# A change to a kernel

A Trainium2 kernel in raw Bass. Each change is traced through the code before it is run; then its result is given, and at the end why.

## The inputs

From the reference program:

~~~python
kernel_name = 'mk_perceiver_d2_seqx_r8_b15bf7'
~~~

The reference program's inputs, by name, type and shape:

~~~text
x: float32 [1, 64, 128]
ctx_1024: float32 [1, 6272, 128]
L0_xattn_Wq: float32 [128, 128]
L0_xattn_bq: float32 [128]
L0_xattn_Wk: float32 [128, 128]
L0_xattn_bk: float32 [128]
L0_xattn_Wv: float32 [128, 128]
L0_xattn_bv: float32 [128]
L0_xattn_Wo: float32 [128, 128]
L0_xattn_bo: float32 [128]
L0_attn_Wq: float32 [16, 64, 128]
L0_attn_bq: float32 [16, 64]
L0_attn_Wk: float32 [16, 64, 128]
L0_attn_bk: float32 [16, 64]
L0_attn_Wv: float32 [16, 64, 128]
L0_attn_bv: float32 [16, 64]
L0_attn_proj: float32 [1024, 128]
L0_ffn_router_w: float32 [128, 8]
L0_ffn_w1: float32 [8, 128, 128]
L0_ffn_w2: float32 [8, 128, 128]
L0_ffn_shared_gate_up: float32 [128, 256]
L0_ffn_shared_down: float32 [128, 128]
L0_ffn_shared_gate_w: float32 [128, 1]
L1_xattn_Wq: float32 [128, 128]
L1_xattn_bq: float32 [128]
L1_xattn_Wk: float32 [128, 128]
L1_xattn_bk: float32 [128]
L1_xattn_Wv: float32 [128, 128]
L1_xattn_bv: float32 [128]
L1_xattn_Wp: float32 [128, 128]
L1_xattn_bp: float32 [128]
L1_xattn_q_gamma: float32 [8]
L1_xattn_q_beta: float32 [8]
L1_xattn_k_gamma: float32 [8]
L1_xattn_k_beta: float32 [8]
L1_attn_qkv_w: float32 [384, 128]
L1_attn_qkv_b: float32 [384]
L1_attn_proj_w: float32 [128, 128]
L1_attn_proj_b: float32 [128]
L1_ffn_gate_w: float32 [128, 32]
L1_ffn_shared_gate_w: float32 [128, 256]
L1_ffn_shared_up_w: float32 [128, 256]
L1_ffn_shared_down_w: float32 [256, 128]
L1_ffn_routed_gate_w: float32 [32, 128, 256]
L1_ffn_routed_up_w: float32 [32, 128, 256]
L1_ffn_routed_down_w: float32 [32, 256, 128]
~~~

## The kernel

This version passes the check below. Parts that the changes do not touch are left out, as marked.

~~~python
from contextlib import ExitStack
import numpy as np
import concourse.bass as bass
from concourse import mybir
F32 = mybir.dt.float32
F32R = mybir.dt.float32r
U32 = mybir.dt.uint32
ALU = mybir.AluOpType
ACT = mybir.ActivationFunctionType
AX = mybir.AxisListType.X
P = 128
T = 64
D = 128
S = 6272
H = 16
DH = D // H
NG = 4
HG = H // NG
GC = HG * DH
GQ = HG * T
NT = S // P
BT = 4
NB = -(-NT // BT)
CW = BT * P
AUG = DH + 1
SH = 16
SD = 64
NP_ = SH // 2
E0, E1 = 8, 32
F0, F1 = 128, 256
EW = 3 * F1
EPS = 1e-5
XSCALE = DH ** -0.5
QROWS = 3 * GC
COPIES = P // GC
KC = [(0, 2), (2, 4), (4, 7), (7, 10), (10, NB)]
CTX_PIECES = [0, 512, 1536, 3072, 4608, S]
KEYS_AHEAD = 6
KEY_COPIES = (0, 1, 0)
SHIFT_ROWS = (3, 7)
STEPS_OF_GROUP = [[0]] + [[b, b + 1] for b in range(1, NB, 2)]
PROBS = 3
SCORE_BANKS = 3
ACC = 3
def halves(i):
    return [(t, min(t + 2, tiles(i))) for t in range(0, tiles(i), 2)]
def half_no(G, i, h=0):
    return G * HALVES + 2 * i + h
def slot_list():
    out = [("max", 1, 0), ("shift", 0, 0)]
    for g in range(1, NG):
        out += [("max", g, k) for k in range(1, NB)]
        if g + 1 < NG:
            out += [("max", g + 1, 0)]
        out += [("shift", g, 0)]
    return out
SLOTS = slot_list()
EARLY_SLOTS = 2
def slots_of_steps():
    out, at, blocks = [], EARLY_SLOTS, 0
    for g in range(NG):
        for step in STEPS_OF_GROUP:
            blocks += len(step)
            ahead = EARLY_SLOTS + 1 + -(-(NB + 1) * blocks // NB)
            upto = min(len(SLOTS) - (blocks < (NG - 1) * NB), ahead)
            out.append(list(range(at, upto)))
            at = upto
    assert at == len(SLOTS)
    return out
STEP_SLOTS = slots_of_steps()
READS_OF_LAYER = NB + len(SLOTS)
def uses_before(l):
    return l * READS_OF_LAYER + NB
STEPS = 2 * (NB + 1)
DONE = {"out": 4, "ln1": 6, "qk": 10, "v": 14, "probs": 16, "z": 16, "ln2": 18, "ffn": 24, "h": STEPS, "ln3": STEPS}
ACT_DONE = {"ln1": 4, "v": 10, "exp": 10, "ln2": 16, "ffn": 18, "ln3": STEPS}
HI_DONE = {"scores": 3, "z": 5, "h": 9, "y": 11}
def v_schedule(c):
    return range(c // 2 + 2, c // 2 + 3) if c in (-4, -2) else range(max(2, c + 2), min(NB, c + 3))
def v_bank(l, c):
    return 2 + c % 2 if l == 0 else c % 4
def width(c):
    return min(CW, S - c * CW)
def tiles(i):
    return min(BT, NT - i * BT)
HALVES = sum(len(halves(i)) for i in range(NB))
HE_CHUNKS = [(0, 2), (2, 8), (8, 16), (16, 24), (24, E1)]
FIRST = [("wk0", P, D), ("bk0", P, 1)]
EARLY = [("wv0", P, D), ("wq0x3", P, NG * QROWS), ("bq0x3", QROWS, NG), ("wo0", P, D)]
LATE = [("wqa", P, SH * SD), ("wka", P, SH * SD), ("wva", P, SH * SD), ("proja", P, NP_ * D),
        ("bqa", P, NP_), ("bka", P, NP_), ("bva", P, SH),
        ("w1", P, (E0 + 2) * F0), ("w2", P, E0 * D), ("sdown0", P, D), ("router0", P, E0 + 1)]
CONST = [("ident", P, P), ("avg", P, P), ("sel", P, 2 * AUG), ("fold", P, T), ("hmask", QROWS, HG),
         ("headmask", P, H), ("causal", P, T), ("iota", P, E1), ("cos", T, DH), ("sin", T, DH),
         ("qgb", QROWS, 2), ("kgb", P, 2), ("x", T, D)]
ROWS = [("bv0", T, D), ("bo0", T, D), ("bv1", T, D), ("bp1", T, D), ("bproj1", T, D), ("bqkv1", T, 3 * D)]
# ... lines 97 to 99 left out
PACKS = {"first": FIRST, "early": EARLY, "late": LATE, "const": CONST, "rows": ROWS, "small1": SMALL1, "raw1": RAW1, "tail1": TAIL1}
def words(pack):
    return sum(w for _, _, w in PACKS[pack])
NEAR = (3 * S - words("tail1")) // EW
assert (E1 - NEAR) * EW <= words("first") + words("early") + words("late")
def perceiver(nc, ctxT, packs, experts, out):
    with ExitStack() as ctx:
        def sb(name, shape, dt=F32):
            return ctx.enter_context(nc.sbuf_tensor(name, shape, dt))
        def sem(name):
            return ctx.enter_context(nc.semaphore(name))
        ps = ctx.enter_context(nc.psum_tensor("ps", [P, 8, 512], F32))
        arena = sb("arena", [P, 3 * S])
        ctx_sb, khi, klo = arena[:, 0:S], arena[:, S:2 * S], arena[:, 2 * S:3 * S]
        kst = sb("kst", [P, 2, S], F32R)
        qst = sb("qst", [P, NG, GQ], F32R)
        vaug = sb("vaug", [P, NT, H, AUG])
        prob = sb("prob", [P, PROBS, BT * GQ])
# ... lines 118 to 124 left out
        spread = sb("spread", [P, P])
# ... lines 126 to 134 left out
        mx = sb("mx", [P, 2, NB])
        mneg = sb("mneg", [P, 2])
        mhl = sb("mhl", [P, 2, GC])
# ... lines 138 to 143 left out
        view = {}
# ... lines 145 to 153 left out
        ident = view["ident"]
        yT = yT2[:, 0:T]
# ... lines 156 to 158 left out
        q_a, q_b, q_d, q_n = (scratch[:, k * GQ:(k + 1) * GQ] for k in range(4))
# ... lines 160 to 163 left out
        SL = (E0 + 2) // 2
# ... lines 165 to 170 left out
        def expert(e):
            return arena[:, e * EW:(e + 1) * EW] if e < NEAR else w0[:, (e - NEAR) * EW:(e - NEAR + 1) * EW]
# ... lines 173 to 188 left out
        max_made = sem("max_made")
        max_read = sem("max_read")
        shift_cols = sem("shift_cols")
        shift_ready = sem("shift_ready")
        scores_done = sem("scores_done")
        exp_done = sem("exp_done")
# ... lines 195 to 206 left out
        def nth(tag):
            return int(tag[2:]) + 1
        def ev(name):
            if name not in once:
                once[name] = sem(name)
            return once[name]
        block = ctx.enter_context(nc.Block())
        @block.sync
        def _(sp):
            def load(pack):
                t, at = base[pack]
                rmax = max(r for _, r, _ in PACKS[pack])
                sp.dma_start(t[0:rmax, at:at + words(pack)], packs[pack][0:rmax, :]).then_inc(in_pack[pack], 16)
            def stack(l, g, k):
                G = NG * l + g
                b0, b1 = KC[k]
                a, b = b0 * CW, min(b1 * CW, S)
                sp.wait_ge(k_split, l * NB + min(b1, NB))
                if G >= 2:
                    sp.wait_ge(scores_done, half_no(G - 2, 0) + min(2 * b1, HALVES))
                else:
                    sp.wait_ge(ones_set, G + 1)
                for c, low in enumerate(KEY_COPIES):
                    sp.dma_start(kst[c:P:COPIES, G % 2, a:b].bitcast(F32),
                                 (klo if low else khi)[g * GC:(g + 1) * GC, a:b]).then_inc(in_stack[G % 2][k], 16)
            def load_experts(i, e0, e1):
                t, at = (arena, e0 * EW) if e0 < NEAR else (w0, (e0 - NEAR) * EW)
                sp.dma_start(t[:, at:at + (e1 - e0) * EW], experts[:, e0 * EW:e1 * EW]).then_inc(in_exp[i], 16)
            def ctx_piece(i):
                a, b = CTX_PIECES[i], CTX_PIECES[i + 1]
                sp.dma_start(ctx_sb[:, a:b], ctxT[:, a:b]).then_inc(in_ctx[i], 16)
            load("first")
            for i in range(len(in_ctx)):
# ... lines 240 to 276 left out
        def _(pool):
            cols = kst[:, 0, :].bitcast(F32)
            nc.gpsimd.memset(cols[:, 0:2 * S // 3], 1.0)
            pool.wait_ge(ln_y, 1)
            nc.gpsimd.memset(cols[:, 2 * S // 3:S], 1.0).then_inc(ones_set, 1)
            pool.wait_ge(ones_set, 1)
            nc.gpsimd.memset(vaug[:, :, :, DH], 1.0).then_inc(v_ones, 1)
            pool.wait_ge(v_ones, 1)
            pool.wait_ge(q_ready, 1)
            nc.gpsimd.memset(kst[:, 1, :].bitcast(F32), 1.0).then_inc(ones_set, 1)
            pool.wait_ge(ones_set, 2)
            pool.wait_ge(av_done, NG * NB)
            nc.gpsimd.memset(flat[:, 0:1024], 0.0).then_inc(ev("qbd_zero"), 1)
            pool.wait_ge(ev("qbd_zero"), 1)
            nc.gpsimd.memset(qst[0:GC, :, :].bitcast(F32), 0.0).then_inc(ev("shift_zero"), 1)
            pool.wait_ge(ev("shift_zero"), 1)
            for c in range(NB):
                a, b = c * CW, c * CW + width(c)
                pool.wait_ge(k_rstd, c + 1)
                nc.gpsimd.tensor_tensor(klo[:, a:b], klo[:, a:b], khi[:, a:b], ALU.mult).then_inc(k_scaled, 1)
        @block.scalar
        def _(act):
            n = [0]
            def link(ins):
                n[0] += 1
                ins.then_inc(act_step, 1)
                act.wait_ge(act_step, n[0])
            act.dma_start(consts[:, :], packs["const"]).then_inc(in_pack["const"], 16)
            nc.scalar.preload_act_table_set("natural_log_exp_and_others")
            def v_out(l, c):
                k = tiles(c)
                act.wait_ge(v_proj, l * NB + c + 1)
                nc.scalar.activation(vaug[:, BT * c:BT * c + k, :, 0:DH],
                                     ps[:, v_bank(l, c), 0:k * D].rearrange("p (t h d) -> p t h d", t=k, h=H),
                                     ACT.Copy).then_inc(v_set, 1)
            def keys0(c):
                a, b = c * CW, c * CW + width(c)
                act.wait_ge(k_proj, c + 1)
                nc.scalar.activation(khi[:, a:b].bitcast(F32R), ps[:, c % 2, 0:width(c)], ACT.Identity,
                                     bias=view["bk0"]).then_inc(k_full, 1)
            key_step = [0]
            def keys_until(n):
                for step in range(key_step[0], n):
# ... lines 320 to 327 left out
                    if step % 2 and c >= 1:
                        v = (c - 1) % 2
                        a, b = (c - 1) * CW, (c - 1) * CW + width(c - 1)
                        act.wait_ge(k_var, c)
                        link(nc.scalar.activation(khi[:, a:b], ps[:, 2 + v, 0:b - a], ACT.Ln, bias=eps_col[:, 0:1]))
                        nc.scalar.activation(khi[:, a:b], khi[:, a:b], ACT.Exp, scale=-0.5).then_inc(k_rstd, 1)
                    key_step[0] = step + 1
            def exps(l):
                for g in range(NG):
                    for i in range(NB):
                        G = NG * l + g
                        B = G * NB + i
                        if B >= PROBS:
                            act.wait_ge(av_done, B - PROBS + 1)
                        for h, (t0, t1) in enumerate(halves(i)):
                            n = half_no(G, i, h)
                            act.wait_ge(scores_done, n + 1)
                            nc.scalar.activation(prob[:, B % PROBS, t0 * GQ:t1 * GQ],
                                                 ps[:, n % SCORE_BANKS, 0:(t1 - t0) * GQ],
                                                 ACT.Exp, scale=XSCALE).then_inc(exp_done, 1)
            def norm_std(tag):
                act.wait_ge(ln_var, nth(tag))
                link(nc.scalar.activation(lnv[:, 0:1], mv[:, 1:2], ACT.Ln, bias=eps_col[0:T, 0:1]))
                nc.scalar.activation(rstd[:, 0:1], lnv[:, 0:1], ACT.Exp, scale=-0.5).then_inc(ln_std, 1)
            act.wait_ge(ev("eps_set"), 1)
            norm_std("ln0")
            act.wait_ge(in_pack["first"], 16)
            for c in range(-KEYS_AHEAD, NB):
                if c + KEYS_AHEAD < NB:
# ... lines 357 to 413 left out
        def _(dve):
            n = [0]
            def link(ins):
                n[0] += 1
                ins.then_inc(dve_step, 1)
                dve.wait_ge(dve_step, n[0])
            V = nc.vector
            def norm(tag, copies=1):
                link(V.bn_stats(st6[:, :], x))
                V.bn_aggr(mv[:, :], st6[:, :]).then_inc(ln_var, 1)
                dve.wait_ge(ln_var, nth(tag))
                dve.wait_ge(ln_std, nth(tag))
                V.tensor_scalar(y[:, :], x, mv[:, 0:1], rstd[:, 0:1], ALU.subtract, ALU.mult).then_inc(ln_y, 1)
                dve.wait_ge(ln_ps, nth(tag))
                V.tensor_copy(yT2[:, 0:copies * T].rearrange("p (c t) -> p c t", t=T),
                              ps[:, 7, 0:T].unsqueeze(1).to_broadcast([P, copies, T])).then_inc(ln_yT, 1)
            def stack_queries(rows):
                V.tensor_copy(q_b.bitcast(F32R), rows)
                link(V.tensor_scalar(q_a, rows, qsel[:, 2:3], None, ALU.mult))
                for h in range(HG):
                    r = slice(h * GC, (h + 1) * GC)
                    last = V.scalar_tensor_tensor(qst[r, :, h * T:(h + 1) * T], q_b[r, :].rearrange("p (g q) -> p g q", g=NG),
                                                  qsel[r, COPIES:COPIES + 1], q_a[r, :].rearrange("p (g q) -> p g q", g=NG),
                                                  ALU.mult, ALU.add)
                last.then_inc(q_ready, 1)
            def max_pair(n, k):
                dve.wait_ge(max_made, n + 1)
                b0 = 4 + 2 * (n % 2)
                V.tensor_reduce(mx[:, :, k], ps[:, b0:b0 + 2, 0:width(k)], AX, ALU.max).then_inc(max_read, 1)
                if k == NB - 1:
                    shift(n + 1)
            def max_slot(l, s):
                kind, g, k = SLOTS[s]
                n = uses_before(l) + s
                if kind == "max":
                    max_pair(n, k)
                    return
                dve.wait_ge(max_made, n + 1)
                V.tensor_tensor(qst[0:GC, g, :], ps[0:GC, 4 + 2 * (n % 2), 0:GQ], qst[0:GC, g, :].bitcast(F32),
                                ALU.add).then_inc(shift_ready, 1)
                dve.wait_ge(shift_ready, NG * l + g + 1)
                dve.sem_inc(max_read, 1)
            def shift(reads):
                dve.wait_ge(max_read, reads)
                link(V.tensor_reduce(mneg[:, :], mx[:, :, :], AX, ALU.max))
                link(V.tensor_scalar(mneg[:, :], mneg[:, :], -1.0, None, ALU.mult))
                hi, lo = (mhl[:, :, r] for r in SHIFT_ROWS)
                link(V.tensor_copy(hi.bitcast(F32R), mneg[:, :]))
                V.tensor_tensor(lo.bitcast(F32R), mneg[:, :], hi, ALU.subtract).then_inc(shift_cols, 1)
            def copy_acc(G):
                dve.wait_ge(av_done, NB * (G + 1))
                if G >= 1:
                    dve.wait_ge(o_ready, G)
                V.tensor_copy(avsb[:, :], ps[:, ACC, 0:GQ]).then_inc(acc_copied, 1)
            key_step = [0]
            def keys_until(n):
                for c in range(key_step[0], min(n, NB)):
                    a, b = c * CW, c * CW + width(c)
                    dve.wait_ge(k_scaled, c + 1)
                    V.tensor_scalar(khi[:, a:b].bitcast(F32R), klo[:, a:b], view["kgb"][:, 1:2], None,
                                    ALU.add).then_inc(k_full, 1)
                    dve.wait_ge(k_full, NB + c + 1)
                    V.scalar_tensor_tensor(klo[:, a:b], klo[:, a:b], view["kgb"][:, 1:2], khi[:, a:b],
                                           ALU.add, ALU.subtract).then_inc(k_split, 1)
                    key_step[0] = c + 1
            def split(c):
                a, b = c * CW, c * CW + width(c)
                dve.wait_ge(k_full, c + 1)
                V.scalar_tensor_tensor(klo[:, a:b], ps[:, c % 2, 0:width(c)], view["bk0"], khi[:, a:b],
                                       ALU.add, ALU.subtract).then_inc(k_split, 1)
            def cross(l):
                G0 = NG * l
                for k in range(NB):
                    if l == 0 and k + KEYS_AHEAD < NB:
                        split(k + KEYS_AHEAD)
                    max_pair(l * READS_OF_LAYER + k, k)
                for s in range(EARLY_SLOTS):
                    max_slot(l, s)
                for n, slots in enumerate(STEP_SLOTS):
                    g, j = divmod(n, len(STEPS_OF_GROUP))
                    for s in slots:
                        max_slot(l, s)
                    if j == 0 and g >= 1:
                        copy_acc(G0 + g - 1)
                    if l == 0 and g == NG - 1 and j == 1:
                        dve.wait_ge(ev("l1_wkps"), 1)
                        V.tensor_copy(wk1c[:, :], ps[:, 7, 0:D])
                        V.tensor_copy(bk1c[:, :], ps[:, 7, D:D + 1])
                        V.tensor_tensor(bk1g[:, :], ps[:, 7, D:D + 1], view["kgb"][:, 0:1], ALU.mult)
                        V.tensor_copy(bq1c[:, :], ps[:, 7, D + 1:D + 2])
                        V.tensor_copy(qgb1[0:QROWS, :], view["qgb"])
                        V.tensor_copy(qgb1[QROWS:P, :], ps[QROWS:P, 7, D + 2:D + 4]).then_inc(ev("l1_wk"), 1)
                        dve.wait_ge(ev("l1_wqps"), 1)
                        V.tensor_copy(wq1c[:, :], ps[:, 5, 0:D]).then_inc(ev("l1_weights"), 1)
                copy_acc(G0 + NG - 1)
            def cross_out(l, bv, bo, tag):
                dve.wait_ge(o_ready, NG * (l + 1))
                o = ps[0:T, ACC, GQ:GQ + H * AUG].rearrange("p (h a) -> p h a", a=AUG)
                link(V.reciprocal(stat[0:T, 0:H], o[:, :, DH]))
                att = y[:, :].rearrange("p (h a) -> p h a", a=DH)
                link(V.tensor_tensor(att, o[:, :, 0:DH], stat[0:T, 0:H].unsqueeze(2).to_broadcast([T, H, DH]), ALU.mult))
                V.tensor_tensor(y[:, :], y[:, :], bv, ALU.add).then_inc(ev(f"{tag}_att"), 1)
                link(V.tensor_tensor(x, x, bo, ALU.add))
                dve.wait_ge(ev(f"{tag}_attps"), 1)
                V.tensor_copy(attT[:, :], ps[:, 6, 0:T]).then_inc(ev(f"{tag}_attT"), 1)
                dve.wait_ge(ev(f"{tag}_proj"), 1)
                link(V.tensor_tensor(x, ps[0:T, 6, 128:256], x, ALU.add))
            def shifted_scores(tag):
                s3 = sa_s[:].rearrange("p (j k) -> p j k", k=T)
                scores3 = ps[:, 6, :].rearrange("p (j k) -> p j k", k=T)
                dve.wait_ge(ev(f"{tag}_scores"), 1)
                link(V.tensor_reduce(stat[:, 0:8], scores3, AX, ALU.max))
                V.tensor_tensor(s3, scores3, stat[:, 0:8].unsqueeze(2).to_broadcast([P, 8, T]),
                                ALU.subtract).then_inc(ev(f"{tag}_shifted"), 1)
            def turned(tag, half):
                dve.wait_ge(ev(f"{tag}_pT"), half + 1)
                V.tensor_copy(sa_pT[0:T, half * 512:(half + 1) * 512], ps[0:T, 4 + half, :]).then_inc(ev(f"{tag}_pTs"), 1)
# ... lines 531 to 537 left out
            V.tensor_copy(spread.rearrange("p (j c) -> p j c", c=COPIES),
                          q_n[:, 0:GC].unsqueeze(2).to_broadcast([P, GC, COPIES])).then_inc(ev("spread"), 1)
            link(V.tensor_tensor(qsel[:, COPIES:], qsel[:, 0:1], qsel[:, 1:2], ALU.add))
            link(V.tensor_tensor(qsel[:, COPIES:], qsel[:, COPIES:], qsel[:, 2:3], ALU.subtract))
            norm("ln0")
            dve.wait_ge(in_pack["first"], 16)
            split(0)
            dve.wait_ge(in_pack["early"], 16)
            dve.wait_ge(ev("q0_ps"), 1)
            link(V.tensor_copy(q_n[:, T:T + 1], ps[:, 6, T:T + 1]))
            for g in range(NG):
                r = slice(g * GC, (g + 1) * GC)
                last = V.tensor_scalar(q_d[r, g * T:(g + 1) * T], ps[r, 6, 0:T], q_n[r, T:T + 1], None, ALU.add)
            last.then_inc(ev("q0_n"), 1)
            dve.wait_ge(ev("q0_rows"), 1)
            stack_queries(ps[:, 6, GQ:2 * GQ])
            for c in range(1, KEYS_AHEAD):
                split(c)
            cross(0)
# ... lines 557 to 629 left out
                r = slice(g * GC, (g + 1) * GC)
                last = V.tensor_scalar(q_d[r, g * T:(g + 1) * T], q_n[r, 0:T], qgb1[r, 0:1], qgb1[r, 1:2], ALU.mult, ALU.add)
            last.then_inc(ev("q1_n"), 1)
            dve.wait_ge(ev("shift_zero"), 1)
            dve.wait_ge(ev("q1_rows"), 1)
            stack_queries(ps[:, 6, GQ:2 * GQ])
            cross(1)
# ... lines 637 to 699 left out
            EC = 8
# ... lines 701 to 725 left out
        def _(pe):
            mm = nc.tensor.matmul
            def one(out_, lhsT, rhs, start=True, stop=True):
                return mm(out_, lhsT, rhs, start=start, stop=stop, skip_group_check=True)
            key_step = [0]
            def keys_until(n):
                for step in range(key_step[0], n):
                    c = step // 2
                    if step % 2 == 0 and c < NB:
                        key_chunk(1, c, wk1c[:, :])
                    if step % 2 and c >= 1:
                        var_chunk(c - 1)
                    key_step[0] = step + 1
            def yT_of(tag):
                pe.wait_ge(ln_y, nth(tag))
                nc.tensor.transpose(ps[:, 7, 0:T], y[:, :], ident[0:T, 0:T]).then_inc(ln_ps, 1)
                pe.wait_ge(ln_yT, nth(tag))
            def key_chunk(l, c, w):
                a, b = c * CW, c * CW + width(c)
                if l == 0:
                    for i in range(len(in_ctx)):
                        if CTX_PIECES[i] <= a < CTX_PIECES[i + 1]:
                            pe.wait_ge(in_ctx[i], 16)
                if c >= 2:
                    pe.wait_ge(k_split if l == 0 else k_sq, c - 1)
                one(ps[:, c % 2, 0:width(c)], w, ctx_sb[:, a:b]).then_inc(k_proj, 1)
            def var_chunk(c):
                a, b = c * CW, c * CW + width(c)
                pe.wait_ge(k_sq, c + 1)
                if c >= 2:
                    pe.wait_ge(k_rstd, c - 1)
                one(ps[:, 2 + c % 2, 0:width(c)], view["avg"], khi[:, a:b]).then_inc(k_var, 1)
            def v_chunk(l, c, w):
                ring = 2 if l == 0 else 4
                if c >= ring:
                    pe.wait_ge(v_set, l * NB + c + 1 - ring)
                for t in range(tiles(c)):
                    a = (BT * c + t) * P
                    last = one(ps[:, v_bank(l, c), t * D:(t + 1) * D], ctx_sb[:, a:a + P], w)
                last.then_inc(v_proj, 1)
            def stack_there(G, k):
                for j, (b0, b1) in enumerate(KC):
                    if b0 == k:
                        pe.wait_ge(in_stack[G % 2][j], 48 * (G // 2 + 1))
            def max_pair(n, G, k):
                stack_there(G, k)
                if n >= 2:
                    pe.wait_ge(max_read, n - 1)
                a, b = k * CW, k * CW + width(k)
                for p in range(2):
                    r = slice(p * P // 2, (p + 1) * P // 2)
                    last = one(ps[:, 4 + 2 * (n % 2) + p, 0:width(k)], qst[r, G % NG, p * P:(p + 1) * P], kst[r, G % 2, a:b])
                last.then_inc(max_made, 1)
            def max_slot(l, s):
                kind, g, k = SLOTS[s]
                n = uses_before(l) + s
                if kind == "max":
                    max_pair(n, NG * l + g, k)
                    return
                pe.wait_ge(shift_cols, NG * l + g + 1)
                pe.wait_ge(max_read, n - 1)
                for p in range(2):
                    last = one(ps[0:GC, 4 + 2 * (n % 2), p * P:(p + 1) * P], mhl[:, p, :], ident)
                last.then_inc(max_made, 1)
            def scores(G, i):
                if i == 0:
                    pe.wait_ge(shift_ready, G + 1)
                for h, (t0, t1) in enumerate(halves(i)):
                    n = half_no(G, i, h)
                    if n % (NG * HALVES) >= SCORE_BANKS:
                        pe.wait_ge(exp_done, n - SCORE_BANKS + 1)
                    for t in range(t0, t1):
                        a = (BT * i + t) * P
                        last = one(ps[:, n % SCORE_BANKS, (t - t0) * GQ:(t - t0 + 1) * GQ], kst[:, G % 2, a:a + P],
                                   qst[:, G % NG, :])
                    last.then_inc(scores_done, 1)
            def weighted(G, i):
                B = NB * G + i
                g = G % NG
                pe.wait_ge(exp_done, half_no(G, i) + len(halves(i)))
                if i == 0 and G >= 1:
                    pe.wait_ge(acc_copied, G)
                for p in range(2):
                    for t in range(tiles(i)):
                        h = HG * g + 2 * p
                        last = one(ps[32 * t:32 * t + 2 * AUG, ACC, p * P:(p + 1) * P],
                                   vaug[:, BT * i + t, h:h + 2, :].rearrange("p h a -> p (h a)"),
                                   prob[:, B % PROBS, t * GQ + p * P:t * GQ + (p + 1) * P],
                                   start=(i == 0 and p == 0), stop=(i == NB - 1))
                last.then_inc(av_done, 1)
            def gather(G):
                g = G % NG
                pe.wait_ge(acc_copied, G + 1)
                for h in range(HG):
                    c = GQ + (HG * g + h) * AUG
                    last = one(ps[0:T, ACC, c:c + AUG], avsb[:, h * T:(h + 1) * T],
                               view["sel"][:, (h % 2) * AUG:(h % 2 + 1) * AUG], start=False)
                last.then_inc(o_ready, 1)
            def cross(l):
                G0 = NG * l
                for s in range(EARLY_SLOTS):
                    max_slot(l, s)
                before = []
                for n, slots in enumerate(STEP_SLOTS):
                    g, j = divmod(n, len(STEPS_OF_GROUP))
                    here = [(G0 + g, i) for i in STEPS_OF_GROUP[j]]
                    left = list(slots)
                    for G, i in here:
                        scores(G, i)
                        if left:
                            max_slot(l, left.pop(0))
                    for s in left:
                        max_slot(l, s)
                    for G, i in before:
                        weighted(G, i)
                    if j == 1 and g >= 1:
                        gather(G0 + g - 1)
                    if l == 0 and g == NG - 1 and j == 1:
                        pe.wait_ge(in_pack["raw1"], 16)
                        pe.wait_ge(max_read, READS_OF_LAYER)
                        one(ps[:, 7, 0:D], view["wk1"], view["cen"])
                        one(ps[:, 7, D:D + 1], view["cen"], view["bk1"])
                        for q in range(NG):
                            one(ps[q * GC:(q + 1) * GC, 7, D + 1:D + 2], view["cen"][0:QROWS, 0:GC], view["bq1x3"][:, q:q + 1])
                        one(ps[QROWS:P, 7, D + 2:D + 4], ident[0:QROWS, 0:GC], view["qgb"]).then_inc(ev("l1_wkps"), 1)
                        one(ps[:, 5, 0:D], view["wq1"], view["cen"]).then_inc(ev("l1_wqps"), 1)
                    before = here
                for G, i in before:
                    weighted(G, i)
                gather(G0 + NG - 1)
            def cross_out(w, tag):
                pe.wait_ge(ev(f"{tag}_att"), 1)
                nc.tensor.transpose(ps[:, 6, 0:T], y[:, :], ident[0:T, 0:T]).then_inc(ev(f"{tag}_attps"), 1)
                pe.wait_ge(ev(f"{tag}_attT"), 1)
                one(ps[0:T, 6, 128:256], attT[:, :], w).then_inc(ev(f"{tag}_proj"), 1)
            def causal_mask():
                one(ps[:, 6, :], ident, view["causal"].unsqueeze(1).to_broadcast([P, 8, T]), stop=False)
            def turn_probs(tag, ready, steps=0):
                pe.wait_ge(ev(ready), 1)
                for j in range(8):
                    last = nc.tensor.transpose(ps[0:T, 4 + j // 4, (j % 4) * P:(j % 4 + 1) * P], sa_s[:, j * T:(j + 1) * T], ident)
                    if j % 4 == 3:
                        last.then_inc(ev(f"{tag}_pT"), 1)
                keys_until(steps)
                pe.wait_ge(ev(f"{tag}_pTs"), 2)
# ... lines 871 to 874 left out
            pe.wait_ge(in_pack["early"], 16)
            for g in range(NG):
                r = slice(g * GC, (g + 1) * GC)
                one(ps[r, 6, 0:T], view["wq0x3"][:, g * QROWS:g * QROWS + GC], yT[:, :])
            for g in range(NG):
                r = slice(g * GC, (g + 1) * GC)
                last = one(ps[r, 6, T:T + 1], ident[0:QROWS, 0:GC], view["bq0x3"][:, g:g + 1])
            last.then_inc(ev("q0_ps"), 1)
            for c in range(-KEYS_AHEAD, NB):
                if 0 < c + KEYS_AHEAD < NB:
                    key_chunk(0, c + KEYS_AHEAD, view["wk0"])
                if c == 1 - KEYS_AHEAD:
                    pe.wait_ge(ev("q0_n"), 1)
                    pe.wait_ge(ev("spread"), 1)
                    one(ps[:, 6, GQ:2 * GQ], spread[:, :], q_d).then_inc(ev("q0_rows"), 1)
                if c == 0:
                    pe.wait_ge(q_ready, 1)
                if c >= 0:
                    max_pair(c, 0, c)
                for v in v_schedule(c):
                    v_chunk(0, v, view["wv0"])
            pe.wait_ge(v_set, NB)
# ... lines 897 to 960 left out
            yT_of("ln3")
            one(ps[:, 6, 0:T], wq1c[:, :], yT[:, :]).then_inc(ev("q1_ps"), 1)
            pe.wait_ge(k_rstd, NB)
            v_chunk(1, 2, view["wv1"])
            pe.wait_ge(ev("q1_sq"), 1)
            one(ps[:, 6, T:2 * T], view["avg"], q_n[:, 0:T]).then_inc(ev("q1_var"), 1)
            v_chunk(1, 3, view["wv1"])
            pe.wait_ge(ev("q1_n"), 1)
            one(ps[:, 6, GQ:2 * GQ], spread[:, :], q_d).then_inc(ev("q1_rows"), 1)
            pe.wait_ge(q_ready, 2)
            for c in range(NB):
                max_pair(READS_OF_LAYER + c, NG, c)
                for v in range(4 + (NB - 4) * c // NB, 4 + (NB - 4) * (c + 1) // NB):
                    v_chunk(1, v, view["wv1"])
            pe.wait_ge(v_set, 2 * NB)
            cross(1)
            cross_out(view["wp1"], "x1")
            yT_of("ln4")
            pe.wait_ge(in_pack["tail1"], 16)
            one(ps[0:T, 4, 0:2 * D], yT[:, :], view["wqkv1"][:, 0:2 * D]).then_inc(ev("sa1_qkps"), 1)
            one(ps[0:T, 5, 0:D], yT[:, :], view["wqkv1"][:, 2 * D:3 * D]).then_inc(ev("sa1_vps"), 1)
            causal_mask()
            pe.wait_ge(ev("sa1_rope"), 1)
# ... lines 984 to 1039 left out
def _constants():
    c = {}
    head = np.arange(P) // DH
    same = (head[:, None] == head[None, :]).astype(np.float32) / DH
# ... lines 1044 to 1047 left out
    c["cen3"] = np.concatenate([np.tile(cen[:, g * GC:(g + 1) * GC], (1, 3)) for g in range(NG)], axis=1)
# ... lines 1049 to 1055 left out
    c["iota"] = np.tile(np.arange(E1, dtype=np.float32), (P, 1))
# ... lines 1057 to 1063 left out
def _blocks(w, n):
    return w.reshape(n, P, -1).transpose(1, 0, 2).reshape(P, -1)
def _layout(i):
    a = dict(_constants())
    rep = lambda v: np.broadcast_to(v[None, :], (T, v.shape[0]))
    g3 = lambda w: np.concatenate([np.tile(w[:, g * GC:(g + 1) * GC], (1, 3)) for g in range(NG)], axis=1)
    b3 = lambda b: np.tile(b.reshape(NG, GC).T, (3, 1))
# ... lines 1071 to 1077 left out
    a["bva"] = np.tile(i["L0_attn_bv"].T, (2, 1))
# ... lines 1079 to 1090 left out
    gb = np.stack([np.tile(i["L1_xattn_q_gamma"], H), np.tile(i["L1_xattn_q_beta"], H)], axis=1)
    a["qgb"] = gb[:QROWS]
    a["kgb"] = np.stack([np.tile(i["L1_xattn_k_gamma"], H), np.tile(i["L1_xattn_k_beta"], H)], axis=1)
# ... lines 1094 to 1100 left out
        at = 0
# ... lines 1102 to 1110 left out
def kernel(**inputs):
    import concourse.bacc as _bacc
    from concourse.bass_utils import run_bass_kernel_spmd as _run
    i = {k: np.asarray(v) for k, v in inputs.items()}
    ctxT, packs, experts = _layout(i)
    arrays = {"in_ctxT": ctxT, "in_experts": experts, **{"in_" + n: a for n, a in packs.items()}}
    nc = _bacc.Bacc("TRN2", target_bir_lowering=False, num_devices=1)
    aps = {n: nc.dram_tensor(n, a.shape, mybir.dt.from_np(a.dtype), kind="ExternalInput").ap() for n, a in arrays.items()}
    out = nc.dram_tensor("out", (T, D), F32, kind="ExternalOutput").ap()
    perceiver(nc, aps["in_ctxT"], {n: aps["in_" + n] for n in packs}, aps["in_experts"], out)
    r = _run(nc, [arrays], core_ids=[0])
    return r.results[0]["out"].reshape(1, T, D)
~~~

## The check

Each version is built for the chip and then run in the instruction-level simulator with its race detector on. The run must end, and the outputs must be finite and agree with the reference within bounds. A version can fail by a data race, a semaphore race, a deadlock, NaN or inf, wrong values, a read of memory that it has not written, or a refusal by the build. The simulator fills memory that was never written with NaN and refuses most reads of bytes that still belong to an earlier tile.

## Change 1, to the kernel above

~~~diff
--- before.py
+++ after.py
@@ -38,52 +38,42 @@
 KEYS_AHEAD = 6
 KEY_COPIES = (0, 1, 0)
 SHIFT_ROWS = (3, 7)
+HALF = P // 2
 STEPS_OF_GROUP = [[0]] + [[b, b + 1] for b in range(1, NB, 2)]
 PROBS = 3
-SCORE_BANKS = 3
-ACC = 3
-def halves(i):
-    return [(t, min(t + 2, tiles(i))) for t in range(0, tiles(i), 2)]
-def half_no(G, i, h=0):
-    return G * HALVES + 2 * i + h
-def slot_list():
-    out = [("max", 1, 0), ("shift", 0, 0)]
-    for g in range(1, NG):
-        out += [("max", g, k) for k in range(1, NB)]
-        if g + 1 < NG:
-            out += [("max", g + 1, 0)]
-        out += [("shift", g, 0)]
-    return out
-SLOTS = slot_list()
-EARLY_SLOTS = 2
-def slots_of_steps():
-    out, at, blocks = [], EARLY_SLOTS, 0
-    for g in range(NG):
-        for step in STEPS_OF_GROUP:
-            blocks += len(step)
-            ahead = EARLY_SLOTS + 1 + -(-(NB + 1) * blocks // NB)
-            upto = min(len(SLOTS) - (blocks < (NG - 1) * NB), ahead)
-            out.append(list(range(at, upto)))
-            at = upto
-    assert at == len(SLOTS)
-    return out
-STEP_SLOTS = slots_of_steps()
-READS_OF_LAYER = NB + len(SLOTS)
-def uses_before(l):
-    return l * READS_OF_LAYER + NB
+MAX_BANKS = (4, 5, 7)
+ACC = 6
+def slots_of_group(g):
+    if g + 1 == NG:
+        return [None] * 2 * len(STEPS_OF_GROUP)
+    out = [("max", g + 1, k) for k in range(2, NB)]
+    out += [("max", g + 2, 0), ("max", g + 2, 1)] if g + 2 < NG else [None, None]
+    return out + [("shift", g + 1, 0)]
+EARLY_SLOTS = [("max", 1, 0), ("max", 1, 1), ("shift", 0, 0)]
+SLOTS = EARLY_SLOTS + [slot for g in range(NG) for slot in slots_of_group(g)]
+def uses(slots):
+    return sum(2 if slot[0] == "max" else 1 for slot in slots if slot)
+USES_OF_LAYER = 2 * NB + uses(SLOTS)
+def slot_no(l, s):
+    made = NB + sum(1 for slot in SLOTS[:s] if slot)
+    of_layer = NB + sum(1 for slot in SLOTS if slot)
+    return l * of_layer + made, l * USES_OF_LAYER + 2 * NB + uses(SLOTS[:s])
+def chunk_no(l, k):
+    return slot_no(l, 0)[0] - NB + k, l * USES_OF_LAYER + 2 * k
 STEPS = 2 * (NB + 1)
 DONE = {"out": 4, "ln1": 6, "qk": 10, "v": 14, "probs": 16, "z": 16, "ln2": 18, "ffn": 24, "h": STEPS, "ln3": STEPS}
 ACT_DONE = {"ln1": 4, "v": 10, "exp": 10, "ln2": 16, "ffn": 18, "ln3": STEPS}
 HI_DONE = {"scores": 3, "z": 5, "h": 9, "y": 11}
 def v_schedule(c):
-    return range(c // 2 + 2, c // 2 + 3) if c in (-4, -2) else range(max(2, c + 2), min(NB, c + 3))
+    done = [0, 0, 1, 1, 2, 2] + [2 + min(6, -(-2 * n // 3)) + max(0, 3 * (n - 8) // 4) for n in range(NB)] + [NB]
+    at = c + KEYS_AHEAD
+    return range(done[at - 1] if at else 0, done[at] if c + 1 < NB else NB)
 def v_bank(l, c):
     return 2 + c % 2 if l == 0 else c % 4
 def width(c):
     return min(CW, S - c * CW)
 def tiles(i):
     return min(BT, NT - i * BT)
-HALVES = sum(len(halves(i)) for i in range(NB))
 HE_CHUNKS = [(0, 2), (2, 8), (8, 16), (16, 24), (24, E1)]
 FIRST = [("wk0", P, D), ("bk0", P, 1)]
 EARLY = [("wv0", P, D), ("wq0x3", P, NG * QROWS), ("bq0x3", QROWS, NG), ("wo0", P, D)]
@@ -223,7 +213,7 @@
                 a, b = b0 * CW, min(b1 * CW, S)
                 sp.wait_ge(k_split, l * NB + min(b1, NB))
                 if G >= 2:
-                    sp.wait_ge(scores_done, half_no(G - 2, 0) + min(2 * b1, HALVES))
+                    sp.wait_ge(scores_done, NB * (G - 2) + b1)
                 else:
                     sp.wait_ge(ones_set, G + 1)
                 for c, low in enumerate(KEY_COPIES):
@@ -288,8 +278,10 @@
             pool.wait_ge(av_done, NG * NB)
             nc.gpsimd.memset(flat[:, 0:1024], 0.0).then_inc(ev("qbd_zero"), 1)
             pool.wait_ge(ev("qbd_zero"), 1)
-            nc.gpsimd.memset(qst[0:GC, :, :].bitcast(F32), 0.0).then_inc(ev("shift_zero"), 1)
-            pool.wait_ge(ev("shift_zero"), 1)
+            for p in range(2):
+                nc.gpsimd.memset(qst[p * HALF:p * HALF + GC, :, p * P + T:(p + 1) * P].bitcast(F32),
+                                 0.0).then_inc(ev("shift_zero"), 1)
+                pool.wait_ge(ev("shift_zero"), p + 1)
             for c in range(NB):
                 a, b = c * CW, c * CW + width(c)
                 pool.wait_ge(k_rstd, c + 1)
@@ -339,12 +331,10 @@
                         B = G * NB + i
                         if B >= PROBS:
                             act.wait_ge(av_done, B - PROBS + 1)
-                        for h, (t0, t1) in enumerate(halves(i)):
-                            n = half_no(G, i, h)
-                            act.wait_ge(scores_done, n + 1)
-                            nc.scalar.activation(prob[:, B % PROBS, t0 * GQ:t1 * GQ],
-                                                 ps[:, n % SCORE_BANKS, 0:(t1 - t0) * GQ],
-                                                 ACT.Exp, scale=XSCALE).then_inc(exp_done, 1)
+                        act.wait_ge(scores_done, B + 1)
+                        b0, w = 2 * (B % 2), tiles(i) * P
+                        nc.scalar.activation(prob[:, B % PROBS, :].rearrange("p (u c) -> p u c", u=2)[:, :, 0:w],
+                                             ps[:, b0:b0 + 2, 0:w], ACT.Exp, scale=XSCALE).then_inc(exp_done, 1)
             def norm_std(tag):
                 act.wait_ge(ln_var, nth(tag))
                 link(nc.scalar.activation(lnv[:, 0:1], mv[:, 1:2], ACT.Ln, bias=eps_col[0:T, 0:1]))
@@ -436,22 +426,26 @@
                                                   qsel[r, COPIES:COPIES + 1], q_a[r, :].rearrange("p (g q) -> p g q", g=NG),
                                                   ALU.mult, ALU.add)
                 last.then_inc(q_ready, 1)
-            def max_pair(n, k):
+            def max_pair(n, u, k):
                 dve.wait_ge(max_made, n + 1)
-                b0 = 4 + 2 * (n % 2)
-                V.tensor_reduce(mx[:, :, k], ps[:, b0:b0 + 2, 0:width(k)], AX, ALU.max).then_inc(max_read, 1)
+                for p in range(2):
+                    V.reduce_max(mx[:, p, k:k + 1], ps[:, MAX_BANKS[(u + p) % 3], 0:width(k)], AX).then_inc(max_read, 1)
                 if k == NB - 1:
-                    shift(n + 1)
+                    shift(u + 2)
             def max_slot(l, s):
+                if SLOTS[s] is None:
+                    return
                 kind, g, k = SLOTS[s]
-                n = uses_before(l) + s
+                n, u = slot_no(l, s)
                 if kind == "max":
-                    max_pair(n, k)
+                    max_pair(n, u, k)
                     return
                 dve.wait_ge(max_made, n + 1)
-                V.tensor_tensor(qst[0:GC, g, :], ps[0:GC, 4 + 2 * (n % 2), 0:GQ], qst[0:GC, g, :].bitcast(F32),
-                                ALU.add).then_inc(shift_ready, 1)
-                dve.wait_ge(shift_ready, NG * l + g + 1)
+                for p in range(2):
+                    r, c = slice(p * HALF, p * HALF + GC), slice(p * P, (p + 1) * P)
+                    V.tensor_tensor(qst[r, g, c], ps[r, MAX_BANKS[u % 3], 0:P], qst[r, g, c].bitcast(F32),
+                                    ALU.add).then_inc(shift_ready, 1)
+                dve.wait_ge(shift_ready, 2 * (NG * l + g + 1))
                 dve.sem_inc(max_read, 1)
             def shift(reads):
                 dve.wait_ge(max_read, reads)
@@ -486,13 +480,13 @@
                 for k in range(NB):
                     if l == 0 and k + KEYS_AHEAD < NB:
                         split(k + KEYS_AHEAD)
-                    max_pair(l * READS_OF_LAYER + k, k)
-                for s in range(EARLY_SLOTS):
+                    max_pair(*chunk_no(l, k), k)
+                for s in range(len(EARLY_SLOTS)):
                     max_slot(l, s)
-                for n, slots in enumerate(STEP_SLOTS):
+                for n in range(NG * len(STEPS_OF_GROUP)):
                     g, j = divmod(n, len(STEPS_OF_GROUP))
-                    for s in slots:
-                        max_slot(l, s)
+                    for s in range(2):
+                        max_slot(l, len(EARLY_SLOTS) + 2 * n + s)
                     if j == 0 and g >= 1:
                         copy_acc(G0 + g - 1)
                     if l == 0 and g == NG - 1 and j == 1:
@@ -544,13 +538,13 @@
             split(0)
             dve.wait_ge(in_pack["early"], 16)
             dve.wait_ge(ev("q0_ps"), 1)
-            link(V.tensor_copy(q_n[:, T:T + 1], ps[:, 6, T:T + 1]))
+            link(V.tensor_copy(q_n[:, T:T + 1], ps[:, 6, GQ + T:GQ + T + 1]))
             for g in range(NG):
                 r = slice(g * GC, (g + 1) * GC)
-                last = V.tensor_scalar(q_d[r, g * T:(g + 1) * T], ps[r, 6, 0:T], q_n[r, T:T + 1], None, ALU.add)
+                last = V.tensor_scalar(q_d[r, g * T:(g + 1) * T], ps[r, 6, GQ:GQ + T], q_n[r, T:T + 1], None, ALU.add)
             last.then_inc(ev("q0_n"), 1)
             dve.wait_ge(ev("q0_rows"), 1)
-            stack_queries(ps[:, 6, GQ:2 * GQ])
+            stack_queries(ps[:, 6, 0:GQ])
             for c in range(1, KEYS_AHEAD):
                 split(c)
             cross(0)
@@ -630,7 +624,7 @@
                 r = slice(g * GC, (g + 1) * GC)
                 last = V.tensor_scalar(q_d[r, g * T:(g + 1) * T], q_n[r, 0:T], qgb1[r, 0:1], qgb1[r, 1:2], ALU.mult, ALU.add)
             last.then_inc(ev("q1_n"), 1)
-            dve.wait_ge(ev("shift_zero"), 1)
+            dve.wait_ge(ev("shift_zero"), 2)
             dve.wait_ge(ev("q1_rows"), 1)
             stack_queries(ps[:, 6, GQ:2 * GQ])
             cross(1)
@@ -767,42 +761,45 @@
                 for j, (b0, b1) in enumerate(KC):
                     if b0 == k:
                         pe.wait_ge(in_stack[G % 2][j], 48 * (G // 2 + 1))
-            def max_pair(n, G, k):
+            def max_pair(n, u, G, k):
                 stack_there(G, k)
-                if n >= 2:
-                    pe.wait_ge(max_read, n - 1)
+                if u >= 2:
+                    pe.wait_ge(max_read, u - 1)
                 a, b = k * CW, k * CW + width(k)
                 for p in range(2):
-                    r = slice(p * P // 2, (p + 1) * P // 2)
-                    last = one(ps[:, 4 + 2 * (n % 2) + p, 0:width(k)], qst[r, G % NG, p * P:(p + 1) * P], kst[r, G % 2, a:b])
+                    r = slice(p * HALF, (p + 1) * HALF)
+                    last = one(ps[:, MAX_BANKS[(u + p) % 3], 0:width(k)], qst[r, G % NG, p * P:(p + 1) * P], kst[r, G % 2, a:b])
                 last.then_inc(max_made, 1)
             def max_slot(l, s):
+                if SLOTS[s] is None:
+                    return
                 kind, g, k = SLOTS[s]
-                n = uses_before(l) + s
+                n, u = slot_no(l, s)
                 if kind == "max":
-                    max_pair(n, NG * l + g, k)
+                    max_pair(n, u, NG * l + g, k)
                     return
                 pe.wait_ge(shift_cols, NG * l + g + 1)
-                pe.wait_ge(max_read, n - 1)
+                pe.wait_ge(max_read, u - 2)
                 for p in range(2):
-                    last = one(ps[0:GC, 4 + 2 * (n % 2), p * P:(p + 1) * P], mhl[:, p, :], ident)
+                    last = one(ps[p * HALF:p * HALF + GC, MAX_BANKS[u % 3], 0:P], mhl[:, p, :], ident)
                 last.then_inc(max_made, 1)
             def scores(G, i):
+                B = NB * G + i
                 if i == 0:
-                    pe.wait_ge(shift_ready, G + 1)
-                for h, (t0, t1) in enumerate(halves(i)):
-                    n = half_no(G, i, h)
-                    if n % (NG * HALVES) >= SCORE_BANKS:
-                        pe.wait_ge(exp_done, n - SCORE_BANKS + 1)
-                    for t in range(t0, t1):
-                        a = (BT * i + t) * P
-                        last = one(ps[:, n % SCORE_BANKS, (t - t0) * GQ:(t - t0 + 1) * GQ], kst[:, G % 2, a:a + P],
-                                   qst[:, G % NG, :])
-                    last.then_inc(scores_done, 1)
+                    pe.wait_ge(shift_ready, 2 * (G + 1))
+                if B % (NG * NB) >= 2:
+                    pe.wait_ge(exp_done, B - 1)
+                for t in range(tiles(i)):
+                    a = (BT * i + t) * P
+                    for p in range(2):
+                        r = slice(p * HALF, (p + 1) * HALF)
+                        last = one(ps[:, 2 * (B % 2) + p, t * P:(t + 1) * P], kst[r, G % 2, a:a + P],
+                                   qst[r, G % NG, p * P:(p + 1) * P])
+                last.then_inc(scores_done, 1)
             def weighted(G, i):
                 B = NB * G + i
                 g = G % NG
-                pe.wait_ge(exp_done, half_no(G, i) + len(halves(i)))
+                pe.wait_ge(exp_done, B + 1)
                 if i == 0 and G >= 1:
                     pe.wait_ge(acc_copied, G)
                 for p in range(2):
@@ -810,7 +807,7 @@
                         h = HG * g + 2 * p
                         last = one(ps[32 * t:32 * t + 2 * AUG, ACC, p * P:(p + 1) * P],
                                    vaug[:, BT * i + t, h:h + 2, :].rearrange("p h a -> p (h a)"),
-                                   prob[:, B % PROBS, t * GQ + p * P:t * GQ + (p + 1) * P],
+                                   prob[:, B % PROBS, p * BT * P + t * P:p * BT * P + (t + 1) * P],
                                    start=(i == 0 and p == 0), stop=(i == NB - 1))
                 last.then_inc(av_done, 1)
             def gather(G):
@@ -823,26 +820,23 @@
                 last.then_inc(o_ready, 1)
             def cross(l):
                 G0 = NG * l
-                for s in range(EARLY_SLOTS):
+                for s in range(len(EARLY_SLOTS)):
                     max_slot(l, s)
                 before = []
-                for n, slots in enumerate(STEP_SLOTS):
+                for n in range(NG * len(STEPS_OF_GROUP)):
                     g, j = divmod(n, len(STEPS_OF_GROUP))
                     here = [(G0 + g, i) for i in STEPS_OF_GROUP[j]]
-                    left = list(slots)
+                    max_slot(l, len(EARLY_SLOTS) + 2 * n)
                     for G, i in here:
                         scores(G, i)
-                        if left:
-                            max_slot(l, left.pop(0))
-                    for s in left:
-                        max_slot(l, s)
+                    max_slot(l, len(EARLY_SLOTS) + 2 * n + 1)
                     for G, i in before:
                         weighted(G, i)
                     if j == 1 and g >= 1:
                         gather(G0 + g - 1)
                     if l == 0 and g == NG - 1 and j == 1:
                         pe.wait_ge(in_pack["raw1"], 16)
-                        pe.wait_ge(max_read, READS_OF_LAYER)
+                        pe.wait_ge(max_read, USES_OF_LAYER)
                         one(ps[:, 7, 0:D], view["wk1"], view["cen"])
                         one(ps[:, 7, D:D + 1], view["cen"], view["bk1"])
                         for q in range(NG):
@@ -875,10 +869,10 @@
             pe.wait_ge(in_pack["early"], 16)
             for g in range(NG):
                 r = slice(g * GC, (g + 1) * GC)
-                one(ps[r, 6, 0:T], view["wq0x3"][:, g * QROWS:g * QROWS + GC], yT[:, :])
+                one(ps[r, 6, GQ:GQ + T], view["wq0x3"][:, g * QROWS:g * QROWS + GC], yT[:, :])
             for g in range(NG):
                 r = slice(g * GC, (g + 1) * GC)
-                last = one(ps[r, 6, T:T + 1], ident[0:QROWS, 0:GC], view["bq0x3"][:, g:g + 1])
+                last = one(ps[r, 6, GQ + T:GQ + T + 1], ident[0:QROWS, 0:GC], view["bq0x3"][:, g:g + 1])
             last.then_inc(ev("q0_ps"), 1)
             for c in range(-KEYS_AHEAD, NB):
                 if 0 < c + KEYS_AHEAD < NB:
@@ -886,11 +880,11 @@
                 if c == 1 - KEYS_AHEAD:
                     pe.wait_ge(ev("q0_n"), 1)
                     pe.wait_ge(ev("spread"), 1)
-                    one(ps[:, 6, GQ:2 * GQ], spread[:, :], q_d).then_inc(ev("q0_rows"), 1)
+                    one(ps[:, 6, 0:GQ], spread[:, :], q_d).then_inc(ev("q0_rows"), 1)
                 if c == 0:
                     pe.wait_ge(q_ready, 1)
                 if c >= 0:
-                    max_pair(c, 0, c)
+                    max_pair(*chunk_no(0, c), 0, c)
                 for v in v_schedule(c):
                     v_chunk(0, v, view["wv0"])
             pe.wait_ge(v_set, NB)
@@ -969,8 +963,8 @@
             one(ps[:, 6, GQ:2 * GQ], spread[:, :], q_d).then_inc(ev("q1_rows"), 1)
             pe.wait_ge(q_ready, 2)
             for c in range(NB):
-                max_pair(READS_OF_LAYER + c, NG, c)
-                for v in range(4 + (NB - 4) * c // NB, 4 + (NB - 4) * (c + 1) // NB):
+                max_pair(*chunk_no(1, c), NG, c)
+                for v in range(4 + (NB - 6) * c // NB, 4 + (NB - 6) * (c + 1) // NB if c + 1 < NB else NB):
                     v_chunk(1, v, view["wv1"])
             pe.wait_ge(v_set, 2 * NB)
             cross(1)
~~~

### Trace

1. The hunks, in order.
 - Constants: SCORE_BANKS, halves and half_no go; MAX_BANKS=(4,5,7), ACC 3→6, new slot lists and counters, new v_schedule.
 - SP stack: new scores_done target.
 - Pool: two zero memsets of qst, so shift_zero reaches 2.
 - ACT: one exp per block over two banks.
 - DVE: two reduce_max per pair; shift added in two quadrants; cross loop; q0 reads move within bank 6; shift_zero wait of 2.
 - PE: max_pair, shift, scores in row halves, weighted's prob index, cross loop, max_read target, q0 columns, layer 1 v loop.

2. Slot lists. NB=13, so STEPS_OF_GROUP has 1+6=7 steps and 14 slots per group. Group 0: 11 maxes (k=2..12), (2,0), (2,1), shift 1 = 14. Group 1 is alike. Group 2: 11 + two None + shift = 14. Group 3: 14 None. Uses: early 5, then 27+27+23 = 82, so USES_OF_LAYER=108. DVE increments max_read 52·2+4 = 108 times. max_made: 13+43 = 56 = 52+4 per layer. PE's `pe.wait_ge(max_read, USES_OF_LAYER)` comes in group 3, after every slot, so it can be met.

3. Does the three-bank ring protect each bank? A pair at use u takes banks u%3 and (u+1)%3, last held by uses u-3 and u-2. `max_read >= u-1` covers both. A shift at u takes one bank, last held by u-3, and `u - 2` covers it. For u=2, banks 7 and 4: the wait is 1, the read of use 0 in bank 4. Bank 7 held the ln0 transpose, whose ln_yT wait is passed. For u=108 in layer 1 the wait is 107, and q_ready 2 follows the earlier DVE reads. The two row tiles p=0 and p=1 always have different banks, as the PSUM page's rule on row tiles asks. This ring holds.

4. Is the DVE count ordered? `dve.sem_inc(max_read, 1)` is a sequencer instruction, but it follows a wait on shift_ready 2(G+1), which needs both adds complete. `shift(u + 2)` waits for both reductions. mx columns 0 and 1 of the next group are written only after the linked reduction of mx. Early maxes (1,0) and (1,1) follow shift(0) on DVE likewise.

5. Shift values. Stacked rows are 4j+copy; the rows with copy 3 in kst are ones, among them 3, 7, 67 and 71. Row-split scores need a shift inside each half. `ps[p*HALF:p*HALF+GC, ...]` receives mhl transposed at partitions 0..31 and 64..95; the adds go to qst rows 0:32 columns 0:128 and rows 64:96 columns 128:256. Those are heads 0,1 and 2,3, each half reading its own rows. PSUM and SBUF inputs begin in the same quadrant. Each start=True clears only its own quadrant of the bank.

6. Does layer 1 start from clean rows? stack_queries rewrites rows 0:32 columns 0:64 and rows 64:96 columns 128:192. The memsets clear columns 64:128 and 192:256 in those rows. All touched bytes are renewed. Columns 128:256 of rows 0:32 are no longer read. Pool runs these after av_done 52; DVE waits for 2, and q_ready 2 carries that to PE.

7. Scores and exp. Block B uses banks 2(B%2) and +1, with t·128 columns; four tiles make 512 fp32, one bank. Block 2 waits exp_done 1 (block 0); block 51 waits 50. Block 52 waits none, but v_set 26 is passed, and weighted has waited exp_done 52. For block 0, banks 0 and 1 held key chunks 12 and 11; shift_ready 2 follows every split on DVE, each of which follows ACT's k_full. Banks 2 and 3 are covered by v_set 13. The exp view is [P,2,w] on both sides; for block 12 w=128. The advanced page says one instruction may read several PSUM banks. weighted reads p·512+t·128, exactly what exp wrote.

8. Can PE and ACT lock? Step with blocks b, b+1: scores(b+1) needs exp(b-1), which needs av_done b-3; weighted has run through b-3, so av_done reaches b-2. At the group change, block 13 needs exp(11), av_done 9, with 11 available. DVE's copy_acc at j=0 waits for weights that PE issues at the end of that same step, after both slots DVE has already served. acc_copied then frees weighted(G,0) at j=1. No cycle.

9. Stack refill. `NB * (G - 2) + b1`: G=2, piece (0,2) waits 2; the last piece waits 13. Its first use, max(2,0), is slot 11 of group 0, in step 5, after scores through block 8 even before that step's own. Earlier max reads precede the scores in PE order, and matmuls complete in order by the TensorE page. Fine.

10. ACC in bank 6. weighted writes only 18 rows per quadrant while `avsb` copies all 128. Are rows 18..31 unwritten when `avsb` copies them? q0_rows now writes `ps[:, 6, 0:GQ]` on all 128 partitions first, so they are written and finite; that answers the column swap. In layer 1 they hold older finite values. Bits: weighted(G,0), p=0, clears all four quadrants; p=1 overwrites; gather's columns are distinct per group and their bits clear. q0 reads finish before q0_n and q_ready, both waited on by PE. cross_out's transpose into bank 6 waits for att, which follows the reads of o. In cross no other producer uses bank 6: max is in 4, 5, 7, l1_wkps in 7 and l1_wqps in 5.

11. v_schedule. done = 0,0,1,1,2,2,2,3,4,4,5,6,6,7,8,8,9,10,11,13. c=-4 gives 0, c=-2 gives 1, c=0 none, c=1 gives 2, c=12 gives 10..12: every chunk once. Each trails its key chunk, so in_ctx has been waited on. Ring two waits v_set c-1. Layer 1: c=12 takes 10..12, c=11 takes 9; 4..12 once each. ACT's v_out loops are left out; in chunk order they match either schedule.

12. Forecast. No fault has appeared. The riskiest new access is the copy of all partitions of bank 6, closed by the full-height q0_rows write to columns 0:256. The remaining doubt lies in left-out lines that might touch the renumbered semaphores or bank 6. A pass is expected.

Verdict before the run: it passes the check (chance of passing: 85 in 100).

### Result

The version passed the check. It also gave the right result on a Trainium2 chip.

## Why change 1 passed

A near version failed with a data race:

~~~text
PsumBankConflict: PSUM bank conflict (core 0): PE WRITE(ps) and the earlier PE WRITE(ps) both use PSUM bank 4, partitions 0-31, and nothing orders them: the earlier instruction is PE instruction #26 and engine PE is only synchronized with PE instructions through #24. PSUM collision: two Tensor Engine matmuls from different row tiles (stationary operands at SBUF partitions 0 and 64, tiling mode 64x128) write the same PSUM bank quadrant (partitions 0-127 and 0-127) without ordering. The PE array runs different row tiles of one tiling mode concurrently; on trn2 this is NRT error 1004 (PSUM_COLLISION) at 4 or more fp32 columns per matmul and silently wrong sums at 1-2 columns.
[cut]
~~~

From that version to this one:

~~~diff
--- before.py
+++ after.py
@@ -539,11 +539,11 @@
             dve.wait_ge(in_pack["early"], 16)
             dve.wait_ge(ev("q0_ps"), 1)
-            link(V.tensor_copy(q_n[:, T:T + 1], ps[:, 6, T:T + 1]))
+            link(V.tensor_copy(q_n[:, T:T + 1], ps[:, 6, GQ + T:GQ + T + 1]))
             for g in range(NG):
                 r = slice(g * GC, (g + 1) * GC)
-                last = V.tensor_scalar(q_d[r, g * T:(g + 1) * T], ps[r, 6, 0:T], q_n[r, T:T + 1], None, ALU.add)
+                last = V.tensor_scalar(q_d[r, g * T:(g + 1) * T], ps[r, 6, GQ:GQ + T], q_n[r, T:T + 1], None, ALU.add)
             last.then_inc(ev("q0_n"), 1)
             dve.wait_ge(ev("q0_rows"), 1)
-            stack_queries(ps[:, 6, GQ:2 * GQ])
+            stack_queries(ps[:, 6, 0:GQ])
             for c in range(1, KEYS_AHEAD):
                 split(c)
@@ -764,5 +764,5 @@
             def max_pair(n, u, G, k):
                 stack_there(G, k)
-                if u >= 3:
+                if u >= 2:
                     pe.wait_ge(max_read, u - 1)
                 a, b = k * CW, k * CW + width(k)
@@ -870,8 +870,8 @@
             for g in range(NG):
                 r = slice(g * GC, (g + 1) * GC)
-                one(ps[r, 6, 0:T], view["wq0x3"][:, g * QROWS:g * QROWS + GC], yT[:, :])
+                one(ps[r, 6, GQ:GQ + T], view["wq0x3"][:, g * QROWS:g * QROWS + GC], yT[:, :])
             for g in range(NG):
                 r = slice(g * GC, (g + 1) * GC)
-                last = one(ps[r, 6, T:T + 1], ident[0:QROWS, 0:GC], view["bq0x3"][:, g:g + 1])
+                last = one(ps[r, 6, GQ + T:GQ + T + 1], ident[0:QROWS, 0:GC], view["bq0x3"][:, g:g + 1])
             last.then_inc(ev("q0_ps"), 1)
             for c in range(-KEYS_AHEAD, NB):
@@ -881,5 +881,5 @@
                     pe.wait_ge(ev("q0_n"), 1)
                     pe.wait_ge(ev("spread"), 1)
-                    one(ps[:, 6, GQ:2 * GQ], spread[:, :], q_d).then_inc(ev("q0_rows"), 1)
+                    one(ps[:, 6, 0:GQ], spread[:, :], q_d).then_inc(ev("q0_rows"), 1)
                 if c == 0:
                     pe.wait_ge(q_ready, 1)
~~~

The easiest place to break is the first reuse in the three-bank ring `MAX_BANKS = (4, 5, 7)`. Use 0 puts its p=0 matmul, from row tile 0, in bank 4 and its p=1 matmul in bank 5. Use 2, the second chunk, puts p=0 in bank 7 and p=1, from row tile 64, back in bank 4. The passing code has `if u >= 2`, so the PE waits for `max_read` of 1. That is DVE's reduction of bank 4, itself made after `max_made`, so the first matmul is complete.

The near version had `if u >= 3`, so use 2 waited for nothing there. The message reports two PE writes in bank 4 from stationary operands at partitions 0 and 64 with nothing ordering them. The pair is likely use 0, p=0 and use 2, p=1; the message numbers only the earlier one, PE #26.

The deciding rule is in the PSUM page and in the message: different row tiles of one tiling mode may not write one bank quadrant unordered, and queue order is not enough. The same wait also keeps use 2 from overwriting bank 4 before DVE reads it. Later uses wait `u - 1`, and a shift waits `u - 2`, which covers its single bank. The older kernel alternated pairs 4,5 and 6,7, with each bank tied to one p, and reused a pair only after its read.

The trace in hindsight. The forecast was right. Step 3 decided it: it placed use 2 in banks 7 and 4, took the wait as 1, and named the row-tile rule, although it applied that rule to the two matmuls of one pair and not to bank 4 across uses 0 and 2. Recounted: 108 uses, 56 `max_made` per layer, and every v chunk issued once. Step 12 ranked the bank 6 copy as the riskiest access, while the near version's failure was in the ring of step 3. The result settles step 12's doubt about left-out users of the counters and bank 6; step 11's `v_out` order and step 10's older layer 1 rows rested on left-out lines.

To carry over. When paired row-tile matmuls move onto a ring with an odd number of banks, take the first reuse by hand: find which use and which row tile last wrote each bank, and check that the wait's guard starts at that use.
